# A change to a kernel

A Trainium2 kernel in raw Bass. Each change is traced through the code before it is run; then its result is given, and at the end why.

## The inputs

From the reference program:

~~~python
kernel_name = 'mk_adj_resnorm_d2_adj_r2_6adcec'
_drawn_inputs = setup_inputs
def setup_inputs(seed: int=0):
    np.random.seed(seed)
    _w = jnp.asarray
    def _rec_inputs():
        import jax
        import jax.numpy as jnp
        _gk = jax.random.key(seed)
        x = -0.0002928 + 1 * jax.random.normal(jax.random.fold_in(_gk, 1), (8192, 128), jnp.float32)
        _a = jax.random.bernoulli(jax.random.fold_in(_gk, 2), 0.000488281, (8192, 8192))
        _a = jnp.logical_or(_a, jnp.eye(8192, dtype=bool))
        _af = _a.astype(jnp.float32)
        _af = _af * jax.random.uniform(jax.random.fold_in(_gk, 3), (8192, 8192), jnp.float32, 0.05, 6.10351e-05)
        adj = _af
        return (x, adj)
    x, adj = _rec_inputs()
    def _L0_gnn_setup():
        import jax, jax.numpy as jnp
        import numpy as np
        N_NODES = 8192
        D_FEAT = 128
        key = jax.random.key(seed)
        k1, k2, k3, k4 = jax.random.split(key, 4)
        X = jax.random.normal(k1, (N_NODES, D_FEAT), dtype=jnp.float32)
        A_hat = jax.random.uniform(k2, (N_NODES, N_NODES), dtype=jnp.float32) / N_NODES
        w = jax.random.uniform(k3, (N_NODES,), dtype=jnp.float32)
        W_agg = jax.random.normal(k4, (D_FEAT, D_FEAT), dtype=jnp.float32) / np.sqrt(D_FEAT)
        return {'X': X, 'A_hat': A_hat, 'w': w, 'W_agg': W_agg}
    _L0_gnn_all = _L0_gnn_setup()
    _L0_gnn_in = {k: v for k, v in _L0_gnn_all.items() if k in ('w', 'W_agg')}
    del _L0_gnn_all
    def _L1_gnn_setup():
        import jax, jax.numpy as jnp
        import numpy as np
        N = 8192
        F_IN = 128
        F_OUT = 128
        EPS = 0.0001
        key = jax.random.key(seed)
        k1, k2, k3 = jax.random.split(key, 3)
        features = jax.random.normal(k1, (N, F_IN), dtype=jnp.float32)
        adj = jax.random.uniform(k2, (N, N), dtype=jnp.float32)
        limit = float(np.sqrt(6.0 / (F_IN + F_OUT)))
        weight = jax.random.uniform(k3, (F_IN, F_OUT), dtype=jnp.float32, minval=-limit, maxval=limit)
        return {'features': features, 'adj': adj, 'weight': weight}
    _L1_gnn_all = _L1_gnn_setup()
    _L1_gnn_in = {k: v for k, v in _L1_gnn_all.items() if k in ('weight',)}
    del _L1_gnn_all
    return {'x': x, 'adj': adj, 'L0_gnn_w': _L0_gnn_in['w'], 'L0_gnn_W_agg': _L0_gnn_in['W_agg'], 'L1_gnn_weight': _L1_gnn_in['weight']}
def setup_inputs(seed=0):
    import zlib
    import numpy as np
    out = dict(_drawn_inputs(seed))
    spreads = {}
    factors = {}
    for name, (base, spread) in spreads.items():
        noise = np.random.default_rng([zlib.crc32(name.encode()), seed]).standard_normal(out[name].shape)
        drawn = base * np.exp(spread * noise) if base else spread * noise
        out[name] = jnp.asarray(drawn.astype(out[name].dtype))
    for name, factor in factors.items():
        out[name] = (out[name] * factor).astype(out[name].dtype)
    return out
~~~

## The kernel

This version passes the check below. Lines that stand in the diff are not repeated here, as marked.

~~~python
import numpy as np
import concourse.bass as bass
from concourse import mybir
from contextlib import ExitStack
F32 = mybir.dt.float32
F32R = mybir.dt.float32r
ALU = mybir.AluOpType
ACT = mybir.ActivationFunctionType
AX = mybir.AxisListType
P = 128
N = 8192
D = 128
# ... lines 13 to 37 stand in the diff
        def ps(name, shape):
            return ctx.enter_context(nc.psum_tensor(name, shape, F32))
        def sem(name):
            return ctx.enter_context(nc.semaphore(name))
        x_hi = sb("x_hi", [P, KT, D], F32R)
        x_lo = sb("x_lo", [P, KT, D], F32R)
# ... lines 44 to 52 stand in the diff
        w1 = sb("w1", [P, D])
        w1_row = sb("w1_row", [P, D])
        w_in = sb("w_in", [KT, P])
        exp_w = sb("exp_w", [P, KT])
        gate = sb("gate", [P, SUB + KT])
        keep = sb("keep", [P, KT])
        minus_half = sb("minus_half", [P, SUB])
        x_in = sb("x_in", [P, 2, XT, D])
        agg = sb("agg", [P, ROWS])
        part_out = sb("part_out", [P, ROWS])
        part_in = sb("part_in", [P, ROWS])
        act_out = sb("act_out", [P, SUB, D])
        inv_sum = sb("inv_sum", [P, SUB])
        v = sb("v", [P, SUB, D])
        sq = sb("sq", [P, SUB, D])
        fold = sb("fold", [P, SUB, D // 2])
        y = sb("y", [P, SUB, D])
# ... lines 70 to 86 stand in the diff
        weights_loaded = sem("weights_loaded")
        ident_ready = sem("ident_ready")
        zeros_ready = sem("zeros_ready")
        w_turned = sem("w_turned")
        exp_done = sem("exp_done")
        gate_step = sem("gate_step")
        pool_step = sem("pool_step")
        agg_ready = sem("agg_ready")
        part_ready = sem("part_ready")
        part_stored = sem("part_stored")
        part_loaded = sem("part_loaded")
# ... lines 98 to 103 stand in the diff
            return r * NSB + (NSB - 1) - c
        def at2(a, b, second, c):
            if second:
                return start2(a, b, True) + (NSB - 1 - c)
            return a * (2 * (NSB + 1) - 1) + b * (NSB + 1) + c + n_pass1
        def start2(a, b, second):
            if second:
# ... lines 111 to 196 stand in the diff
                    for c in reversed(range(NSB)):
                        n = at1(r, c)
                        if c == NSB - 2:
                            pe.wait_ge(exp_done, 1)
                            pe.wait_ge(part_ready, r)
                            nc.tensor.matmul(acc_z[:, :], zeros[:, 0:P], zeros[:, :],
                                             start=True, stop=True)
                        pe.wait_ge(x_ready, NSB - c)
# ... lines 205 to 277 stand in the diff
                                                scale=gate[:, bass.ds(nxt * SUB + s, 1)])
                last.then_inc(act_done, 1)
# ... lines 280 to 286 stand in the diff
                last.then_inc(act_done, 1)
# ... lines 288 to 325 stand in the diff
        def _(dve):
            nc.vector.memset(zeros[:, :].bitcast(F32), 0.0).then_inc(zeros_ready, 1)
            dve.wait_ge(exp_done, 1)
            nc.vector.tensor_scalar(exp_w[:, :], exp_w[:, :], 1.0, None, ALU.add).then_inc(gate_step, 1)
            dve.wait_ge(gate_step, 1)
            nc.vector.reciprocal(gate[:, SUB:], exp_w[:, :]).then_inc(gate_step, 1)
# ... lines 332 to 394 stand in the diff
            g = nc.gpsimd
            g.memset(ident[:, :], 0.0).then_inc(pool_step, 1)
            pool.wait_ge(pool_step, 1)
# ... lines 398 to 418 stand in the diff
            pool.wait_ge(pool_step, NSB + 3)
            def wide(ap):
                return ap.unsqueeze(2).to_broadcast([P, SUB, D])
            def row_sum(step, dst, src):
                half = D // 2
                step(g.tensor_tensor(fold[:, :, 0:half], src[:, :, 0:half], src[:, :, half:D], ALU.add))
                while half > 2:
                    half //= 2
                    step(g.tensor_tensor(fold[:, :, 0:half], fold[:, :, 0:half],
                                         fold[:, :, half:2 * half], ALU.add))
                step(g.tensor_tensor(dst, fold[:, :, 0], fold[:, :, 1], ALU.add))
            def norm(step, dst):
                row_sum(step, mean[:, :], v)
                step(g.tensor_scalar(mean[:, :], mean[:, :], 1.0 / D, None, ALU.mult))
                step(g.tensor_tensor(v[:, :, :], v[:, :, :], wide(mean[:, :]), ALU.subtract))
                step(g.tensor_tensor(sq[:, :, :], v[:, :, :], v[:, :, :], ALU.mult))
                row_sum(step, var[:, :], sq)
                step(g.tensor_scalar(var[:, :], var[:, :], 1.0 / D, LN_EPS, ALU.mult, ALU.add))
                step(g.tensor_tensor(rstd[:, :], var[:, :], minus_half[:, :], ALU.pow))
                return g.tensor_tensor(dst, v[:, :, :], wide(rstd[:, :]), ALU.mult)
            def counter():
                pool.sem_clear(pool_step)
                count = [0]
                def step(ins):
                    count[0] += 1
                    ins.then_inc(pool_step, 1)
                    pool.wait_ge(pool_step, count[0])
                return step, count
            with pool.Fori(0, NROW) as r:
                step, count = counter()
                tiles = bass.ds(r * SUB, SUB)
                pool.wait_ge(part_ready, r + 1)
                pool.dma_start(partial[r], part_out[:, :]).then_inc(part_stored, 16)
                step(g.tensor_tensor(v[:, :, :], x_hi[:, tiles, :].bitcast(F32),
                                     x_lo[:, tiles, :].bitcast(F32), ALU.add))
# ... lines 454 to 459 stand in the diff
                step(g.tensor_copy(z_hi[:, tiles, :], y[:, :, :]))
                pool.wait_ge(part_stored, r * 16 + 16)
                g.tensor_tensor(z_lo[:, tiles, :], y[:, :, :], z_hi[:, tiles, :].bitcast(F32),
# ... lines 463 to 472 stand in the diff
                        step(g.tensor_tensor(v[:, :, :], z_hi[:, tiles, :].bitcast(F32),
                                             z_lo[:, tiles, :].bitcast(F32), ALU.add))
                        pool.dma_start(part_in[:, :], partial[r]).then_inc(part_loaded, 16)
# ... lines 476 to 487 stand in the diff
    from concourse.bass_utils import run_bass_kernel_spmd
    nc = bacc.Bacc("TRN2", target_bir_lowering=False, num_devices=1)
    arrays, args = {}, []
    for name in _INS:
        a = np.ascontiguousarray(inputs[name])
        arrays[name] = a
        args.append(nc.dram_tensor(name, a.shape, mybir.dt.from_np(a.dtype), kind="ExternalInput").ap())
    out = nc.dram_tensor("y_out", (N, D), F32, kind="ExternalOutput").ap()
    build(nc, *args, out)
    return run_bass_kernel_spmd(nc, [arrays], core_ids=[0]).results[0]["y_out"]
~~~

## The check

Each version is built for the chip and then run in the instruction-level simulator with its race detector on. The run must end, and the outputs must be finite and agree with the reference within bounds. A version can fail by a data race, a semaphore race, a deadlock, NaN or inf, wrong values, a read of memory that it has not written, or a refusal by the build. The simulator fills memory that was never written with NaN and refuses most reads of bytes that still belong to an earlier tile.

## Change 1, to the kernel above

~~~diff
--- before.py
+++ after.py
@@ -13,25 +13,30 @@
 ROWS = 512
 SUB = ROWS // P
 NROW = N // ROWS
-KU = 2
-UCOLS = KU * P
-NU = 4
-SCOLS = NU * UCOLS
+TILES = 4
+Q = P // 4
+HALF = ROWS // 2
+GROUPS = HALF // Q
+LCOLS = 2 * P
+SCOLS = 2 * ROWS
 NSB = N // SCOLS
 KT = N // P
-RB = SCOLS // ROWS
-XT = 8
-TSLOTS = 2
+XT = SCOLS // P
+PSLOTS = 2
 LN_EPS = 1e-5
 OUT_EPS = 1e-4
 def build(nc, x, adj, w, w_agg, weight, out):
     assert NROW * ROWS == N and NSB * SCOLS == N and SCOLS == 2 * ROWS and NROW % 4 == 0
     n_pass1 = NROW * NSB
     partial = nc.dram_tensor("partial", (NROW, P, ROWS), F32, kind="Internal").ap()
-    a_units = adj.rearrange("(r s p) (c k) -> r c p s k", s=SUB, p=P, k=UCOLS)
-    x_tiles = x.rearrange("(t p) d -> p t d", p=P)
-    out_tiles = out.rearrange("(r s p) d -> r p s d", s=SUB, p=P)
-    w_rows = w.rearrange("(t p) -> t p", p=P)
+    a_p = adj.rearrange("(r s p) (c k) -> r c p s k", s=SUB, p=P, k=LCOLS)
+    a_d = adj.rearrange("(r g i) (q k) -> r q i g k", g=GROUPS, i=Q, k=P)
+    x_rows = x.rearrange("(r t p) d -> r p t d", t=TILES, p=P)
+    x_quarter = x.rearrange("(r q t i) d -> r q i t d", q=4, t=TILES, i=Q)
+    out_rows = out.rearrange("(r t p) d -> r p t d", t=TILES, p=P)
+    out_quarter = out.rearrange("(r q t i) d -> r q i t d", q=4, t=TILES, i=Q)
+    w_rows = w.rearrange("(r t p) -> t r p", t=TILES, p=P)
+    w_quarter = w.rearrange("(r q t i) -> t r q i", q=4, t=TILES, i=Q)
     with ExitStack() as ctx:
         def sb(name, shape, dt=F32):
             return ctx.enter_context(nc.sbuf_tensor(name, shape, dt))
@@ -44,9 +49,10 @@
         z_hi = sb("z_hi", [P, KT, D], F32R)
         z_lo = sb("z_lo", [P, KT, D], F32R)
         x1_last = sb("x1_last", [P, KT])
-        raw = sb("raw", [P, NU, SUB, UCOLS])
-        a_hi = sb("a_hi", [P, NU, KU, ROWS], F32R)
-        a_lo = sb("a_lo", [P, NU, KU, ROWS], F32R)
+        raw_p = sb("raw_p", [P, 2, SUB, LCOLS])
+        raw_d = sb("raw_d", [P, 2, GROUPS, P])
+        a_hi = sb("a_hi", [P, 2 * TILES, ROWS], F32R)
+        a_lo = sb("a_lo", [P, 2 * TILES, ROWS], F32R)
         ident = sb("ident", [P, P])
         zeros = sb("zeros", [P, ROWS], F32R)
         w0 = sb("w0", [P, D])
@@ -70,17 +76,23 @@
         mean = sb("mean", [P, SUB])
         var = sb("var", [P, SUB])
         rstd = sb("rstd", [P, SUB])
-        turned = ps("turned", [P, TSLOTS, KU, ROWS])
+        turned_p = ps("turned_p", [P, PSLOTS, ROWS])
+        turned_d = ps("turned_d", [P, TILES, HALF])
         acc = ps("acc", [P, 2, ROWS])
         acc_z = ps("acc_z", [P, ROWS])
         sums = acc_z[:, 0:SUB]
         w_cols = acc_z[:, 0:KT]
         dense = ps("dense", [P, SUB, D])
-        raw_loaded = [sem(f"raw_loaded{u}") for u in range(NU)]
-        turn_done = sem("turn_done")
-        hi_done = sem("hi_done")
-        lo_done = sem("lo_done")
-        mul_done = sem("mul_done")
+        p_loaded = [sem(f"p_loaded{v}") for v in range(2)]
+        d_loaded = [sem(f"d_loaded{h}") for h in range(2)]
+        p_turned = sem("p_turned")
+        p_hi = sem("p_hi")
+        p_lo = sem("p_lo")
+        p_mul = sem("p_mul")
+        d_turned = sem("d_turned")
+        d_hi = sem("d_hi")
+        d_lo = sem("d_lo")
+        d_mul = sem("d_mul")
         x_loaded = [sem(f"x_loaded{b}") for b in range(2)]
         x_ready = sem("x_ready")
         w_loaded = sem("w_loaded")
@@ -98,6 +110,7 @@
         dense_done = sem("dense_done")
         inv_done = sem("inv_done")
         act_done = sem("act_done")
+        act_read = sem("act_read")
         row_out = sem("row_out")
         y_stored = sem("y_stored")
         def at1(r, c):
@@ -111,86 +124,107 @@
                 return a * (2 * (NSB + 1) - 1) + b * (NSB + 1) + (n_pass1 + NSB)
             return a * (2 * (NSB + 1)) + b * (NSB + 1) + n_pass1
         def multiplied_before(n):
-            return n * NU + NU
+            return n * 2 + 2
+        def by_tile(ap, odd, tiled=False):
+            if odd:
+                return ap.rearrange("p (t q i) -> p t q i", t=TILES, q=4)
+            order = "p (t q i) -> p q t i" if tiled else "p (q t i) -> p q t i"
+            return ap.rearrange(order, t=TILES, q=4)
         block = ctx.enter_context(nc.Block())
         @block.sync
         def _(sp):
             def load(n, r, c):
-                for u in range(NU):
-                    sp.wait_ge(turn_done, n * NU + (u + 1))
-                    sp.dma_start(raw[:, u], a_units[r, c * NU + u]).then_inc(raw_loaded[u], 16)
+                for h in range(2):
+                    sp.wait_ge(d_turned, n * 2 + (h + 1))
+                    for q in range(4):
+                        sp.dma_start(raw_d[q * Q:(q + 1) * Q, h], a_d[r * 2 + h, c * XT + q]
+                                     ).then_inc(d_loaded[h], 16)
+                    sp.wait_ge(p_turned, n * TILES + 2 * (h + 1))
+                    sp.dma_start(raw_p[:, h], a_p[r, c * (XT // 2) + (2 + h)]
+                                 ).then_inc(p_loaded[h], 16)
             with sp.Fori(0, NROW) as r:
                 with sp.Fori(0, NSB) as k:
                     load(r * NSB + k, r, k * -1 + (NSB - 1))
             with sp.Fori(0, NROW // 4) as a:
-                with sp.Fori(0, 2) as b:
+                for b in range(2):
                     with sp.Fori(a, NSB) as c:
                         load(at2(a, b, False, c), a * 2 + b, c)
                     with sp.Fori(0, a + 1) as j:
-                        load(start2(a, b, True) + j, a * -2 + b * -1 + (NROW - 1),
-                             j * -1 + (NSB - 1))
+                        load(start2(a, b, True) + j, a * -2 + (NROW - 1 - b), j * -1 + (NSB - 1))
         @block.tensor
         def _(pe):
-            def turn(n, u):
-                slot = u % TSLOTS
-                pe.wait_ge(raw_loaded[u], n * 16 + 16)
-                for kk in range(KU):
-                    for s in range(SUB):
-                        last = nc.tensor.transpose(turned[:, slot, kk, s * P:(s + 1) * P],
-                                                   raw[:, u, s, kk * P:(kk + 1) * P], ident[:, :])
-                last.then_inc(turn_done, 1)
-            def product(dst, left, right, start=False, stop=False):
-                return nc.tensor.matmul(dst, left, right, start=start, stop=stop,
+            def turn(n, j):
+                pe.wait_ge(p_loaded[j // 2], n * 16 + 16)
+                for s in range(SUB):
+                    last = nc.tensor.transpose(
+                        turned_p[:, j % PSLOTS, s * P:(s + 1) * P],
+                        raw_p[:, j // 2, s, (j % 2) * P:(j % 2 + 1) * P], ident[:, :])
+                last.then_inc(p_turned, 1)
+            def product(dst, left, right, start=False):
+                return nc.tensor.matmul(dst, left, right, start=start, stop=False,
                                         skip_group_check=True)
-            def turn_ahead(n, u):
-                pe.wait_ge(lo_done, n * NU + (u + 1))
-                ahead = u + TSLOTS
-                turn(n + ahead // NU, ahead % NU)
-            def multiply(n, u, c, dst, hi, lo, start, stop, z_too=None, ahead_if=None):
-                tiles = [(c * NU + u) * KU + kk for kk in range(KU)]
-                pe.wait_ge(hi_done, n * NU + (u + 1))
-                for kk, t in enumerate(tiles):
-                    product(dst, lo[:, t, :], a_hi[:, u, kk, :], start=start and kk == 0)
-                    product(dst, hi[:, t, :], a_hi[:, u, kk, :])
+            def three(dst, hi, lo, t, at, start=False):
+                product(dst, lo[:, t, :], a_hi[at], start=start)
+                product(dst, hi[:, t, :], a_hi[at])
+                return product(dst, hi[:, t, :], a_lo[at])
+            def multiply_p(n, j, c, dst, hi, lo, start, z_too=None, ahead_if=None):
+                t, at = c * XT + TILES + j, (slice(None), TILES + j, slice(None))
+                pe.wait_ge(p_hi, n * TILES + (j + 1))
+                product(dst, lo[:, t, :], a_hi[at], start=start)
+                product(dst, hi[:, t, :], a_hi[at])
+                pe.wait_ge(p_lo, n * TILES + (j + 1))
+                ahead = j + PSLOTS
                 if ahead_if is None:
-                    turn_ahead(n, u)
+                    turn(n + ahead // TILES, ahead % TILES)
                 else:
-                    pe.wait_ge(lo_done, n * NU + (u + 1))
                     with pe.If(ahead_if):
-                        turn_ahead(n, u)
+                        turn(n + ahead // TILES, ahead % TILES)
                 if z_too is not None:
                     with pe.If(z_too):
-                        for kk, t in enumerate(tiles):
-                            product(acc_z[:, :], z_lo[:, t, :], a_hi[:, u, kk, :])
-                            product(acc_z[:, :], z_hi[:, t, :], a_hi[:, u, kk, :])
-                            product(acc_z[:, :], z_hi[:, t, :], a_lo[:, u, kk, :])
-                for kk, t in enumerate(tiles):
-                    last = product(dst, hi[:, t, :], a_lo[:, u, kk, :], stop=stop and kk == KU - 1)
-                last.then_inc(mul_done, 1)
+                        three(acc_z[:, :], z_hi, z_lo, t, at)
+                product(dst, hi[:, t, :], a_lo[at]).then_inc(p_mul, 1)
+            def multiply_d(n, h, c, dst, hi, lo, z_too=None):
+                rows = slice(h * HALF, (h + 1) * HALF)
+                pe.wait_ge(d_lo, n * 2 + (h + 1))
+                if z_too is not None:
+                    with pe.If(z_too):
+                        for t in range(TILES):
+                            three(acc_z[:, rows], z_hi, z_lo, c * XT + t, (slice(None), t, rows))
+                for t in range(TILES):
+                    last = three(dst[:, rows], hi, lo, c * XT + t, (slice(None), t, rows))
+                last.then_inc(d_mul, 1)
+            def multiply(n, c, dst, hi, lo, start, z_too=None, ahead_if=None, between=None):
+                for h in range(2):
+                    for j in (2 * h, 2 * h + 1):
+                        multiply_p(n, j, c, dst, hi, lo, start and j == 0, z_too,
+                                   ahead_if if h else None)
+                    multiply_d(n, h, c, dst, hi, lo, z_too)
+                    if between and h == 0:
+                        between()
             def dense_layer(count, weights):
                 pe.wait_ge(agg_ready, count + 2)
                 pe.wait_ge(act_done, count)
-                for s in range(SUB):
-                    last = nc.tensor.matmul(dense[:, s, :], agg[:, s * P:(s + 1) * P], weights[:, :],
+                for t in range(TILES):
+                    last = nc.tensor.matmul(dense[:, t, :], agg_tile(t), weights[:, :],
                                             start=True, stop=True)
                 return last
             def row_sums(count):
                 pe.wait_ge(agg_ready, count + 2)
-                for s in range(SUB):
-                    nc.tensor.matmul(sums[:, s:s + 1], agg[:, s * P:(s + 1) * P],
-                                     ident[:, D - 1:D], start=True, stop=True)
-            pe.sem_inc(turn_done, NU)
-            pe.sem_inc(mul_done, NU)
+                for t in range(TILES):
+                    nc.tensor.matmul(sums[:, t:t + 1], agg_tile(t), ident[:, D - 1:D],
+                                     start=True, stop=True)
+            def agg_tile(t):
+                return agg[:, t * P:(t + 1) * P]
             pe.sem_inc(agg_ready, 2)
             pe.sem_inc(act_done, 1)
             pe.sem_inc(row_out, 1)
             pe.wait_ge(ident_ready, 1)
-            pe.wait_ge(w_loaded, 16)
+            pe.wait_ge(w_loaded, 16 * 2 * TILES)
             nc.tensor.transpose(w_cols, w_in[:, :], ident[0:KT, 0:KT]).then_inc(w_turned, 1)
             pe.wait_ge(zeros_ready, 1)
             pe.wait_ge(weights_loaded, 48)
-            for u in range(TSLOTS):
-                turn(0, u)
+            for j in range(PSLOTS):
+                turn(0, j)
             with pe.Fori(0, NROW // 2) as a:
                 for b in range(2):
                     r = a * 2 + b
@@ -205,73 +239,87 @@
                         if c < NSB - 1:
                             with pe.If(c < a):
                                 pe.wait_ge(row_out, 2 * c + 3)
-                        for u in range(NU):
-                            first, last = c == NSB - 1 and u == 0, c == 0 and u == NU - 1
-                            if first:
-                                pe.wait_ge(agg_ready, r + 1)
-                            multiply(n, u, c, acc[:, b, :], x_hi, x_lo, first, last,
-                                     z_too=(c < a) if c < NSB - 1 else None)
-                            if c == NSB - 1 and u == 1:
-                                if b == 0:
-                                    with pe.If(a > 0):
-                                        dense_layer(r, w0).then_inc(dense_done, 1)
-                                else:
+                        first = c == NSB - 1
+                        if first:
+                            pe.wait_ge(agg_ready, r + 1)
+                        def finish0():
+                            if b:
+                                dense_layer(r, w0).then_inc(dense_done, 1)
+                            else:
+                                with pe.If(a > 0):
                                     dense_layer(r, w0).then_inc(dense_done, 1)
+                        multiply(n, c, acc[:, b, :], x_hi, x_lo, first, None if first else c < a,
+                                 between=finish0 if first else None)
             dense_layer(NROW, w0).then_inc(dense_done, 1)
             def finish2(count):
                 row_sums(count)
                 dense_layer(count, w1).then_inc(dense_done, 1)
             def block2(a, b, second):
-                before = a * 4 + b * 2 + (NROW + second)
+                before = a * 4 + (NROW + 2 * b + second)
+                def finish():
+                    if b or second:
+                        finish2(before)
+                    else:
+                        with pe.If(a > 0):
+                            finish2(before)
+                def superblock(c):
+                    pe.wait_ge(row_out, min(2 * c + 3, NROW + 1))
+                    def between():
+                        if c == (NSB - 1 if second else 0):
+                            finish()
+                        elif not second and c < NROW // 4:
+                            with pe.If(a > c - 1):
+                                finish()
+                    end = second and b and c == NSB - NROW // 4
+                    multiply(at2(a, b, second, c), c, acc[:, second, :], z_hi, z_lo, False,
+                             ahead_if=(a < NROW // 4 - 1) if end else None, between=between)
+                pe.wait_ge(agg_ready, before + 1)
+                nc.tensor.matmul(acc[:, second, :], zeros[:, 0:P], zeros[:, :], start=True, stop=True)
                 for c in reversed(range(NSB)) if second else range(NSB):
-                    n = at2(a, b, second, c)
-                    def superblock():
-                        pe.wait_ge(row_out, min(2 * c + 3, NROW + 1))
-                        for u in range(NU):
-                            end = second and c == NSB - NROW // 4 and u >= NU - TSLOTS
-                            multiply(n, u, c, acc[:, second, :], z_hi, z_lo, False,
-                                     False,
-                                     ahead_if=(a * 2 + b < NROW // 2 - 1) if end else None)
-                            if c == NSB - 1 and u == TSLOTS - 1:
-                                if second:
-                                    finish2(before)
-                                else:
-                                    with pe.If(a * 2 + b > 0):
-                                        finish2(before)
-                    if c == NSB - 1:
-                        superblock()
+                    if (c == NSB - 1) if second else (c >= NROW // 4 - 1):
+                        superblock(c)
+                    elif second and c < NSB - NROW // 4:
+                        continue
                     else:
-                        with pe.If(c >= a if not second else c + a >= NSB - 1):
-                            superblock()
+                        with pe.If(c + a > NSB - 2 if second else a < c + 1):
+                            superblock(c)
             with pe.Fori(0, NROW // 4) as a:
-                with pe.Fori(0, 2) as b:
+                for b in range(2):
                     for second in (0, 1):
-                        done = a * 4 + b * 2 + (NROW + second)
-                        pe.wait_ge(agg_ready, done + 1)
-                        nc.tensor.matmul(acc[:, second, :], zeros[:, 0:P], zeros[:, :],
-                                         start=True, stop=True)
                         block2(a, b, second)
             finish2(2 * NROW)
         @block.scalar
         def _(act):
-            act.dma_start(w_in[:, :], w_rows).then_inc(w_loaded, 16)
+            for t in range(TILES):
+                act.dma_start(w_in[t::XT, :], w_quarter[t, 0::2]).then_inc(w_loaded, 16)
+                act.dma_start(w_in[TILES + t::XT, :], w_rows[t, 1::2]).then_inc(w_loaded, 16)
             act.dma_start(w0[:, :], w_agg).then_inc(weights_loaded, 16)
             act.dma_start(w1[:, :], weight).then_inc(weights_loaded, 16)
             act.dma_start(w1_row[:, :], weight[D - 1:D, :].to_broadcast([P, D])
                           ).then_inc(weights_loaded, 16)
             act.wait_ge(w_turned, 1)
             nc.scalar.activation(exp_w[:, :], w_cols, ACT.Exp, scale=-1.0).then_inc(exp_done, 1)
-            def high(n, u):
-                act.wait_ge(turn_done, n * NU + (u + 1 + NU))
-                act.wait_ge(mul_done, n * NU + (u + 1))
-                nc.scalar.activation(a_hi[:, u], turned[:, u % TSLOTS], ACT.Copy
-                                     ).then_inc(hi_done, 1)
+            def high_p(n, j):
+                act.wait_ge(p_turned, n * TILES + (j + 1 + TILES))
+                act.wait_ge(p_mul, n * TILES + (j + 1))
+                nc.scalar.activation(a_hi[:, TILES + j], turned_p[:, j % PSLOTS], ACT.Copy
+                                     ).then_inc(p_hi, 1)
+            def high_d(n, h):
+                act.wait_ge(d_turned, n * 2 + (h + 3))
+                act.wait_ge(d_mul, n * 2 + (h + 1))
+                nc.scalar.activation(a_hi[:, 0:TILES, h * HALF:(h + 1) * HALF], turned_d[:, :, :],
+                                     ACT.Copy).then_inc(d_hi, 1)
+            def high(n, h):
+                high_p(n, 2 * h)
+                high_p(n, 2 * h + 1)
+                high_d(n, h)
             def aggregate(nxt, b):
-                act.wait_ge(mul_done, multiplied_before(nxt * NSB))
-                nc.scalar.activation(agg[:, :], acc[:, b, :], ACT.Copy).then_inc(agg_ready, 1)
+                act.wait_ge(d_mul, multiplied_before(nxt * NSB))
+                nc.scalar.activation(by_tile(agg[:, :], b, True), by_tile(acc[:, b, :], b), ACT.Copy
+                                     ).then_inc(agg_ready, 1)
             def relu0(nxt):
                 act.wait_ge(dense_done, nxt)
-                act.wait_ge(row_out, nxt)
+                act.wait_ge(act_read, nxt)
                 act.wait_ge(gate_step, 3)
                 for s in range(SUB):
                     last = nc.scalar.activation(act_out[:, s, :], dense[:, s, :], ACT.Relu,
@@ -280,7 +328,7 @@
             def relu1(n2):
                 act.wait_ge(dense_done, n2 + NROW)
                 act.wait_ge(inv_done, n2)
-                act.wait_ge(row_out, n2 + NROW)
+                act.wait_ge(act_read, n2 + NROW)
                 for s in range(SUB):
                     last = nc.scalar.activation(act_out[:, s, :], dense[:, s, :], ACT.Relu,
                                                 scale=inv_sum[:, s:s + 1])
@@ -288,38 +336,36 @@
             with act.Fori(0, NROW // 2) as a:
                 for b in range(2):
                     r = a * 2 + b
-                    for u in range(TSLOTS):
-                        high(r * NSB, u)
+                    high(r * NSB, 0)
                     if b:
                         aggregate(r, 0)
                     else:
                         with act.If(a > 0):
                             aggregate(r, 1)
-                    for u in range(TSLOTS, NU):
-                        high(r * NSB, u)
+                    high(r * NSB, 1)
                     if b:
                         relu0(r)
                     else:
                         with act.If(a > 0):
                             relu0(r)
                     with act.Fori(1, NSB) as k:
-                        for u in range(NU):
-                            high(r * NSB + k, u)
+                        for h in range(2):
+                            high(r * NSB + k, h)
             aggregate(NROW, 1)
             relu0(NROW)
             with act.Fori(0, NROW // 4) as a:
-                with act.Fori(0, 2) as b:
+                for b in range(2):
                     for second in (0, 1):
-                        before = a * 4 + b * 2 + second
+                        before = a * 4 + (2 * b + second)
                         left = a + 1 if second else NSB - a
                         with act.Fori(0, left) as j:
-                            for u in range(NU):
-                                high(start2(a, b, second) + j, u)
-                            with act.If(j < 1 if second else j + 1 >= left):
-                                if second:
+                            for h in range(2):
+                                high(start2(a, b, second) + j, h)
+                            with act.If(j < 1):
+                                if b or second:
                                     relu1(before)
                                 else:
-                                    with act.If(a * 2 + b > 0):
+                                    with act.If(a > 0):
                                         relu1(before)
             relu1(NROW)
         @block.vector
@@ -332,63 +378,72 @@
             dve.wait_ge(gate_step, 2)
             nc.vector.tensor_scalar(keep[:, :], gate[:, SUB:], -1.0, 2.0, ALU.mult, ALU.add
                                     ).then_inc(gate_step, 1)
-            def low(n, u):
-                dve.wait_ge(hi_done, n * NU + (u + 1))
-                nc.vector.tensor_tensor(a_lo[:, u], turned[:, u % TSLOTS],
-                                        a_hi[:, u].bitcast(F32), ALU.subtract).then_inc(lo_done, 1)
+            def low_p(n, j):
+                dve.wait_ge(p_hi, n * TILES + (j + 1))
+                nc.vector.tensor_tensor(a_lo[:, TILES + j], turned_p[:, j % PSLOTS],
+                                        a_hi[:, TILES + j].bitcast(F32), ALU.subtract
+                                        ).then_inc(p_lo, 1)
+            def low(n, h):
+                rows = slice(h * HALF, (h + 1) * HALF)
+                dve.wait_ge(d_loaded[h], n * 64 + 64)
+                dve.wait_ge(d_lo, n * 2 + h)
+                nc.vector.transpose(
+                    turned_d[:, :, :].rearrange("p t (g i) -> p t g i", g=GROUPS),
+                    raw_d[:, h].rearrange("p g (t i) -> p t g i", t=TILES)).then_inc(d_turned, 1)
+                low_p(n, 2 * h)
+                low_p(n, 2 * h + 1)
+                dve.wait_ge(d_hi, n * 2 + (h + 1))
+                nc.vector.tensor_tensor(a_lo[:, 0:TILES, rows], turned_d[:, :, :],
+                                        a_hi[:, 0:TILES, rows].bitcast(F32), ALU.subtract
+                                        ).then_inc(d_lo, 1)
             def save_part(nxt):
-                dve.wait_ge(mul_done, multiplied_before(nxt * NSB))
+                dve.wait_ge(d_mul, multiplied_before(nxt * NSB))
                 dve.wait_ge(row_out, nxt)
                 nc.vector.tensor_copy(part_out[:, :], acc_z[:, :]).then_inc(part_ready, 1)
             with dve.Fori(0, NROW // 2) as a:
                 for b in range(2):
                     r = a * 2 + b
-                    for u in range(TSLOTS):
-                        low(r * NSB, u)
+                    low(r * NSB, 0)
                     if b:
                         save_part(r)
                     else:
                         with dve.If(a > 0):
                             save_part(r)
-                    for u in range(TSLOTS, NU):
-                        low(r * NSB, u)
+                    low(r * NSB, 1)
                     with dve.Fori(1, NSB) as k:
-                        for u in range(NU):
-                            low(r * NSB + k, u)
+                        for h in range(2):
+                            low(r * NSB + k, h)
             save_part(NROW)
-            def aggregate(n2, nxt, which):
-                dve.wait_ge(mul_done, multiplied_before(nxt))
+            def aggregate(n2, nxt, which, odd):
+                dve.wait_ge(d_mul, multiplied_before(nxt))
                 dve.wait_ge(part_loaded, n2 * 16)
-                nc.vector.tensor_tensor(agg[:, :], acc[:, which, :], part_in[:, :],
+                nc.vector.tensor_tensor(by_tile(agg[:, :], odd, True), by_tile(acc[:, which, :], odd),
+                                        by_tile(part_in[:, :], odd),
                                         ALU.add).then_inc(agg_ready, 1)
             def inverse(n2):
                 dve.wait_ge(dense_done, n2 + NROW)
                 nc.vector.reciprocal(inv_sum[:, :], sums).then_inc(inv_done, 1)
             with dve.Fori(0, NROW // 4) as a:
-                with dve.Fori(0, 2) as b:
+                for b in range(2):
                     for second in (0, 1):
-                        before = a * 4 + b * 2 + second
+                        before = a * 4 + (2 * b + second)
                         left = a + 1 if second else NSB - a
                         begin = start2(a, b, second)
+                        def previous(what, *args):
+                            if b or second:
+                                what(*args)
+                            else:
+                                with dve.If(a > 0):
+                                    what(*args)
                         with dve.Fori(0, left) as j:
-                            n = begin + j
-                            for u in range(TSLOTS):
-                                low(n, u)
-                            with dve.If(j < 1 if second else j + 1 >= left):
-                                if second:
-                                    aggregate(before, begin, 0)
-                                else:
-                                    with dve.If(a * 2 + b > 0):
-                                        aggregate(before, begin, 1)
-                            for u in range(TSLOTS, NU):
-                                low(n, u)
-                            with dve.If(j < 1 if second else j + 1 >= left):
-                                if second:
-                                    inverse(before)
-                                else:
-                                    with dve.If(a * 2 + b > 0):
-                                        inverse(before)
-            aggregate(NROW, n_pass1 + NROW // 2 * (NSB + 1), 1)
+                            low(begin + j, 0)
+                            with dve.If(j < 1):
+                                previous(aggregate, before, begin, 1 - second,
+                                         b)
+                            low(begin + j, 1)
+                            with dve.If(j < 1):
+                                previous(inverse, before)
+            aggregate(NROW, n_pass1 + NROW // 2 * (NSB + 1), 1, 0)
             inverse(NROW)
         @block.gpsimd
         def _(pool):
@@ -398,21 +453,24 @@
             g.affine_select(out=ident[:, :], in_=ident[:, :], compare_op=ALU.not_equal, fill=1.0,
                             base=0, pattern=[[-1, P]], channel_multiplier=1).then_inc(ident_ready, 1)
             g.memset(minus_half[:, :], -0.5).then_inc(pool_step, 1)
-            for k in range(2):
-                c = NSB - 1 - k
-                pool.dma_start(x_in[:, k], x_tiles[:, c * XT:(c + 1) * XT, :]).then_inc(x_loaded[k], 16)
+            def load_x(k):
+                r = 2 * (NSB - 1 - k)
+                for q in range(4):
+                    pool.dma_start(x_in[q * Q:(q + 1) * Q, k % 2, 0:TILES], x_quarter[r, q]
+                                   ).then_inc(x_loaded[k % 2], 16)
+                pool.dma_start(x_in[:, k % 2, TILES:XT], x_rows[r + 1]).then_inc(x_loaded[k % 2], 16)
+            load_x(0)
+            load_x(1)
             for k in range(NSB):
                 tiles = slice((NSB - 1 - k) * XT, (NSB - k) * XT)
-                pool.wait_ge(x_loaded[k % 2], 16 * (k // 2) + 16)
+                pool.wait_ge(x_loaded[k % 2], 80 * (k // 2) + 80)
                 g.tensor_copy(x_hi[:, tiles, :], x_in[:, k % 2]).then_inc(pool_step, 1)
                 pool.wait_ge(pool_step, 3 + k)
                 g.tensor_tensor(x_lo[:, tiles, :], x_in[:, k % 2], x_hi[:, tiles, :].bitcast(F32),
                                 ALU.subtract).then_inc(x_ready, 1)
                 if k + 2 < NSB:
                     pool.wait_ge(x_ready, k + 1)
-                    c = NSB - 3 - k
-                    pool.dma_start(x_in[:, k % 2], x_tiles[:, c * XT:(c + 1) * XT, :]
-                                   ).then_inc(x_loaded[k % 2], 16)
+                    load_x(k + 2)
             pool.wait_ge(weights_loaded, 48)
             g.tensor_tensor(w1[:, :], w1[:, :], w1_row[:, :], ALU.subtract).then_inc(pool_step, 1)
             pool.wait_ge(gate_step, 3)
@@ -454,6 +512,7 @@
                 step(g.tensor_tensor(v[:, :, :], v[:, :, :], wide(keep[:, tiles]), ALU.mult))
                 pool.wait_ge(act_done, r + 2)
                 step(g.tensor_tensor(v[:, :, :], v[:, :, :], act_out[:, :, :], ALU.add))
+                pool.sem_inc(act_read, 1)
                 step(norm(step, y[:, :, :]))
                 step(g.tensor_copy(x1_last[:, tiles], y[:, :, D - 1]))
                 step(g.memset(y[:, :, D - 1:D], 1.0))
@@ -463,10 +522,10 @@
                                 ALU.subtract).then_inc(row_out, 1)
             pool.wait_ge(part_stored, NROW * 16)
             with pool.Fori(0, NROW // 4) as a:
-                with pool.Fori(0, 2) as b:
+                for b in range(2):
                     for second in (0, 1):
-                        g2 = a * 4 + b * 2 + second
-                        r = a * -2 + b * -1 + (NROW - 1) if second else a * 2 + b
+                        g2 = a * 4 + (2 * b + second)
+                        r = a * -2 + (NROW - 1 - b) if second else a * 2 + b
                         tiles = bass.ds(r * SUB, SUB)
                         step, count = counter()
                         pool.wait_ge(agg_ready, g2 + (NROW + 2))
@@ -476,12 +535,17 @@
                         step(g.tensor_copy(v[:, :, D - 1], x1_last[:, tiles]))
                         pool.wait_ge(act_done, g2 + (NROW + 2))
                         step(g.tensor_scalar(sq[:, :, :], act_out[:, :, :], OUT_EPS, None, ALU.add))
+                        pool.sem_inc(act_read, 1)
                         step(g.tensor_tensor(v[:, :, :], v[:, :, :], sq[:, :, :], ALU.add))
-                        pool.wait_ge(y_stored, g2 * 16)
+                        pool.wait_ge(y_stored, a * 160 + (0, 64, 80, 96)[2 * b + second])
                         step(norm(step, y[:, :, :]))
-                        pool.sem_inc(row_out, 1)
-                        pool.dma_start(out_tiles[r], y[:, :, :]).then_inc(y_stored, 16)
-            pool.wait_ge(y_stored, NROW * 16)
+                        if (second + b) % 2:
+                            pool.dma_start(out_rows[r], y[:, :, :]).then_inc(y_stored, 16)
+                        else:
+                            for q in range(4):
+                                pool.dma_start(out_quarter[r, q], y[q * Q:(q + 1) * Q]
+                                               ).then_inc(y_stored, 16)
+            pool.wait_ge(y_stored, NROW // 4 * 160)
 _INS = ["x", "adj", "L0_gnn_w", "L0_gnn_W_agg", "L1_gnn_weight"]
 def kernel(**inputs):
     import concourse.bacc as bacc
~~~

### Trace

1. The hunks in order:
- Constants: TILES=4, Q=32, HALF=256, GROUPS=8, LCOLS=256, SCOLS=1024, NSB=8, KT=64, XT=8, PSLOTS=2. New DRAM views are `a_p`, `a_d`, `x_rows`/`x_quarter`, `out_rows`/`out_quarter`, `w_rows`/`w_quarter`.
- SBUF: `raw` becomes `raw_p` and `raw_d`; `a_hi` and `a_lo` become [P, 8, 512].
- PSUM: `turned` becomes `turned_p` and `turned_d`.
- Semaphores: `raw_loaded`, `turn_done`, `hi_done`, `lo_done`, `mul_done` become `p_loaded`/`d_loaded`, `p_turned`, `p_hi`, `p_lo`, `p_mul`, `d_turned`, `d_hi`, `d_lo`, `d_mul`. `act_read` is new.
- `multiplied_before` becomes n*2+2; `by_tile` is new.
- SP: two kinds of load per half.
- PE: `turn`, `multiply_p`, `multiply_d`, `dense_layer`; two `pe.sem_inc` lines removed; `w_loaded` count raised; product loops restructured.
- ACT: `w_in` loads split, `high_p`/`high_d`, `aggregate` permuted, relu waits moved to `act_read`.
- DVE: `vector.transpose` into PSUM, `low_p`, `low`, `aggregate`.
- Pool: `load_x`, `act_read` increments, `row_out` increment of phase 2 removed, new stores and `y_stored` counts.

2. Space. `raw` was 4*4*256*4 = 16384 bytes; `raw_p` is 2*4*256*4 = 8192 and `raw_d` is 2*8*128*4 = 8192. `a_hi` was 4*2*512*4 = 16384 and is now 8*512*4 = 16384. No growth. PSUM: `turned_p` 2 banks, `turned_d` 4*256*4 = 4096 bytes = 2 banks, `acc` 2, `acc_z` 1, `dense` 1, in all 8. It fits.

3. Layout of the D half. `a_d[r*2+h, c*XT+q]` is [32, 8, 128], and so is `raw_d[q*Q:(q+1)*Q, h]`. Partition q*32+i holds row g*32+i, columns of tile c*8+q. The Trainium skill says the VectorE transpose works on 32×32 blocks, so block (t, g) puts column q*128+t*32+i on partition q*32+i. `x_quarter` uses the order (q t i) too, with partition q*32+i and slot t. The contraction indices agree. `a_p` with index c*4+2+h covers tiles c*8+4 to c*8+7, matching `TILES + j`. The output is fp32, a 4-byte write, which VectorE may make to PSUM.

4. `w_in` loads: `w_in[t::XT, :]` is [8, 128], while `w_quarter[t, 0::2]` is [8, 4, 32]. Equal counts of 1024 elements, different ranks. Does `dma_start` take this? No printed line settles it, so it stays a small possibility of a refusal. Count: 8 DMAs of 16 give 128, and PE waits for `16 * 2 * TILES` = 128. That count closes.

5. SP, first trip: r=0, k=0, n=0, h=0. First instruction: `sp.wait_ge(d_turned, n * 2 + (h + 1))`, so d_turned >= 1. Who raises it first? The old code waited for turn_done >= 1 on its first trip and was satisfied by `pe.sem_inc(turn_done, NU)`. The diff removes that line and `pe.sem_inc(mul_done, NU)`, and puts only the function `agg_tile` in their place. The remaining seeds are `agg_ready` by 2, `act_done` by 1 and `row_out` by 1.

6. All increments of `d_turned`: one, `.then_inc(d_turned, 1)` on `nc.vector.transpose` in `low`. The name is new, so every use stands in added lines; the unprinted parts are the diff itself. Before that transpose, DVE executes `dve.wait_ge(d_loaded[h], n * 64 + 64)`, here d_loaded[0] >= 64. `d_loaded[0]` rises only by the SP's four DMAs, which stand behind SP's wait for d_turned >= 1. That is a closed cycle with both values at 0.

7. Could another engine break it? PE: `turn(0, 0)` waits `p_loaded[0]` >= 16. That DMA stands behind both the D load and `sp.wait_ge(p_turned, 2)` on SP. `p_turned` is raised only by `turn`. So PE stops as well, and a second cycle exists for the P half. SP never gets past its first instruction.

8. Do the other constants suppose a seed? ACT: `act.wait_ge(d_turned, n * 2 + (h + 3))` is 3 at n=0, h=0, meaning two seeds plus one transpose. `high_p` asks for p_turned >= 5 at n=0, j=0, four seeds plus one, and p_mul >= 1 before any product. `high_d` asks for d_mul >= 1, and `multiplied_before(0)` is 2. All suppose seeds of 4, 2, 4 and 2 that no line provides. The steady counts agree with those seeds: with them, SP at n=0, h=0 would pass at once.

9. `act_read`: `relu0(1)` waits act_read >= 1. Pool raises it for r=0 after `pool.wait_ge(act_done, r + 2)`, so act_done >= 2, of which one is the seed and the second comes from `relu0(1)`. The old `row_out` had a seed of 1; `act_read` has none. This is a third cycle, later and independent.

10. Remaining places on Pool. `load_x` issues five DMAs of 16, so 80 per load; the waits `80 * (k // 2) + 80` agree, and the reload follows x_ready >= k+1. `y_stored`: the four groups of a trip add 64, 16, 16, 64, total 160; waits of 0, 64, 80, 96 plus a*160 agree, and the final count 4*160 is `NROW // 4 * 160`. `row_out` in phase 2 needs at most NROW+1 = 17, which is the seed plus 16 from phase 1, so the removed increment is not missed.

11. Would a race show earlier? Before the stall only the constants, weights, ident, x split and gate run. `w_cols` is written by PE after w_loaded >= 128 and read by ACT after `w_turned`. `x_in` is guarded as in step 10. Nothing found there.

12. Ranking: the cycle of steps 5 and 6 is certain on every schedule and is met at SP's first instruction. The cycles of steps 7 and 9 come behind it. The rank mismatch of step 4 is the only thing that might come sooner, and it is unsettled. The forecast is a hang: SP waits for d_turned >= 1, DVE for d_loaded[0] >= 64 and PE for p_loaded[0] >= 16.

Verdict before the run: it deadlocks (chance of passing: 2 in 100).

### Result

The version deadlocked.

~~~text
DeadlockException: Deadlock detected!
simulate(): machine quiescent with 21 timeline(s) still parked — deadlock:
  Core 0: DVE waits for SP, SP waits for DVE.
  The program has branches, so an instruction said to be still to come may never run.
  Core 0: DVE is stuck at I-6247 (RegisterAlu, just before kernel.py:390): d_loaded0 (Sem102) is 0 and must be >= 64. SP I-87 (DMACopy, kernel.py:140) would add 16, but comes 2 instructions after I-7338, where SP is stuck; 19 more instructions would add to it.
  Core 0: SP is stuck at I-7338 (Fus
~~~

## Trying a fix

Steps 5 and 6 found it: DVE at `d_loaded0` 0 of 64 and SP parked form that cycle; the message is cut at SP's wait. Steps 8 and 9 list the remaining missing seeds. A repair restores 2, 4, 2, 4 and 1 beside the surviving PE seeds.

~~~diff
--- before.py
+++ after.py
@@ -216,4 +216,9 @@
             def agg_tile(t):
                 return agg[:, t * P:(t + 1) * P]
+            pe.sem_inc(d_turned, 2)
+            pe.sem_inc(p_turned, TILES)
+            pe.sem_inc(d_mul, 2)
+            pe.sem_inc(p_mul, TILES)
+            pe.sem_inc(act_read, 1)
             pe.sem_inc(agg_ready, 2)
             pe.sem_inc(act_done, 1)
~~~

SP's first waits, 1 and 2 on `d_turned` and 2 and 4 on `p_turned`, are met by the seeds; its next round needs 3, one real transpose. `high_p`, `high_d`, `multiplied_before` and `relu0(1)` close likewise. Later increments are ordered after the seeds, so no semaphore race is expected. The hang hid the 32×32 transpose into PSUM and the permuted aggregates, whose indices agree on recount; they are the remaining risk. Chance of passing: 88 in 100.

The patched version passed the check.

The run confirms that the five seeds end the deadlock and that the loads, the transposes into PSUM, the permuted aggregates and the stores agree with the reference; the patched version was not run on a chip. The patch cures the fault: every steady wait keeps its count, and no overlap and no part of the change is given up. The seeds were tested together, so no run proves one alone.

## Why change 1 failed

A wait whose only increments lie behind it in a cycle never ends; the rule comes from the code. Before the change, `pe.sem_inc(turn_done, NU)` and `pe.sem_inc(mul_done, NU)` stated that the buffers start free. A chip would be harmed too, since the hang page of the Trainium skill names unsatisfiable semaphore waits as a usual cause of a kernel hang; a chip run of this version is not run.

The trace in hindsight. The forecast of a hang was right, and steps 5 and 6 decided it. Step 8 recounts to the seeds of the patched version, though its list "4, 2, 4 and 2" names no order: `p_turned` 4, `d_turned` 2, `p_mul` 4, `d_mul` 2. Step 9's missing `act_read` seed is supplied by `pe.sem_inc(act_read, 1)`. Step 4's doubt about the differing ranks of the `w_in` loads is settled: the build accepted them, and the patched version passed with them.

To carry over. When a change moves waits from semaphores that carried starting credits to new ones, list each new semaphore's first wait and check that its seed, or an increment not behind that wait, can meet it.
